# A change to a kernel

A Trainium2 kernel in raw Bass. Each change is traced through the code before it is run; then its result is given, and at the end why.

## The inputs

The reference program's inputs, by name, type and shape:

~~~text
x: float32 [128, 128, 256]
ctx_1024: float32 [128, 128, 256]
mask_1x1xSxS2_ik1: int32 [1, 1, 128, 128]
L0_attn_Wq: float32 [256, 256]
L0_attn_bq: float32 [256]
L0_attn_Wk: float32 [256, 256]
L0_attn_bk: float32 [256]
L0_attn_Wv: float32 [256, 256]
L0_attn_bv: float32 [256]
L0_attn_Wo: float32 [256, 256]
L0_attn_bo: float32 [256]
L0_xattn_wq_w: float32 [256, 256]
L0_xattn_wq_b: float32 [256]
L0_xattn_wk_w: float32 [256, 256]
L0_xattn_wk_b: float32 [256]
L0_xattn_wv_w: float32 [256, 256]
L0_xattn_wv_b: float32 [256]
L0_xattn_wo_w: float32 [256, 256]
L0_xattn_wo_b: float32 [256]
L0_ffn_W_fc: float32 [1024, 256]
L0_ffn_ln_w: float32 [1024]
L0_ffn_ln_b: float32 [1024]
L0_ffn_W_proj: float32 [256, 1024]
~~~

## The kernel

This version passes the check below. Parts that the changes do not touch are left out, as marked.

~~~python
from contextlib import ExitStack
import concourse.bass as bass
from concourse import mybir
F32, F16, BF16, I32 = mybir.dt.float32, mybir.dt.float16, mybir.dt.bfloat16, mybir.dt.int32
ALU = mybir.AluOpType
ACT = mybir.ActivationFunctionType
AX = mybir.AxisListType
P = 128
B, S, D = 128, 128, 256
H = 16
HD = D // H
F = 1024
G = 4
NG = B // G
T = G * S
KT = D // P
# ... lines 17 to 23 stand in the diff
BLOCKS = S // VW
WS = 8.0
SHIFT = WS * WS
EXP_SCALE = 1.0 / (HD ** 0.5 * SHIFT)
LN_EPS = 1e-5
GAMMA_EPS = 1e-6
MASKED = 1e-9
NEG = -1e30
# ... lines 32 to 39 stand in the diff
                 xWq, xbq, xWk, xbk, xWv, xbv, xWo, xbo, Wfc, lnw, lnb, Wp):
        self.x, self.ctx, self.mask = x, ctx, mask
        self.weights = [sWq, sWk, sWv, sWo, xWq, xWk, xWv, xWo]
        self.qk_biases = [sbq, sbk, xbq, xbk]
        self.v_biases, self.o_biases = [sbv, xbv], [sbo, xbo]
        self.Wfc, self.lnw, self.lnb, self.Wp = Wfc, lnw, lnb, Wp
class Shared:
    def __init__(self, sb):
        self.WT = sb("WT", [P, 8, 2, KT, D], F16)
        self.wfcT = sb("wfcT", [P, KT, F], F16)
        self.wpT = sb("wpT", [P, FT, D], F16)
        self.bcol = sb("bcol", [P, 4, KT])
        self.boB = sb("boB", [P, 2, D])
        self.lnwc = sb("lnwc", [P, FT])
        self.s2B = sb("s2B", [P, D])
        self.c2B = sb("c2B", [P, D])
        self.ident = sb("ident", [P, P])
        self.ident16 = sb("ident16", [P, P], F16)
        self.pick = sb("pick", [P, 2, P], BF16)
        self.sel = sb("sel", [P, FT // 2, KT], F16)
# ... lines 60 to 67 left out
    sb = lambda name, shape, dt=F32: stack.enter_context(nc.sbuf_tensor(name, shape, dt))
    ps = lambda name, shape, dt=F32: stack.enter_context(nc.psum_tensor(name, shape, dt))
    sem = lambda name: program.enter_context(nc.semaphore(name))
    return sb, ps, sem
def wait(engine, sem, count):
    if not isinstance(count, int) or count > 0:
        engine.wait_ge(sem, count)
# ... lines 75 to 77 left out
        sb, _, _ = allocators(nc, stack, stack)
# ... lines 79 to 153 left out
def setup(nc, program, ins, sh):
    WT, wfcT, wpT, bcol, boB, c2B, s2B = sh.WT, sh.wfcT, sh.wpT, sh.bcol, sh.boB, sh.c2B, sh.s2B
    ident, ident16, pick, mhalf = sh.ident, sh.ident16, sh.pick, sh.mhalf
    maskB, maskBT, maskcT, cntL, mfloor = sh.maskB, sh.maskBT, sh.maskcT, sh.cntL, sh.mfloor
    with ExitStack() as stack:
        sb, ps, sem = allocators(nc, stack, program)
# ... lines 160 to 162 left out
        wpT32 = sb("wpT32", [P, FT, D])
        lnb_col = sb("lnb_col", [P, FT])
        bv_col = sb("bv_col", [P, 2 * KT])
        bvB = sb("bvB", [P, 2, 2 * KT, P], F16)
        lnB = sb("lnB", [P, FT, P])
        ones = sb("ones", [P, P])
        asum = sb("asum", [P, 2])
        thr = sb("thr", [P, 2])
        nthr = sb("nthr", [P, 2])
        cntW = sb("cntW", [P, 1])
        imask = sb("imask", [P, S], I32)
        maskc = sb("maskc", [P, S])
        maskc2 = sb("maskc2", [P, 2, 2, HALF])
        ident2 = sb("ident2", [P, 2, 2, HALF])
        wnat = sb("wnat", [P, 8, KT, D])
        bank = ps("setup_bank", [P, 8, 512])
        w_in = [sem("w_in%d" % n) for n in range(8)]
        f_in, bias_in, lnb_in, lnw_in, mask_in = sem("f_in"), sem("bias_in"), sem("lnb_in"), sem("lnw_in"), sem("mask_in")
        zeroed, consts = sem("zeroed"), sem("consts")
        w_T, w_hi, w_lo = sem("w_T"), sem("w_hi"), sem("w_lo")
        abs_done, total_done, gamma_done, thr_done = sem("abs_done"), sem("total_done"), sem("gamma_done"), sem("thr_done")
        neg_done, tern_done = sem("neg_done"), sem("tern_done")
        fc_T, fc_out, pj_T, pj_out = sem("fc_T"), sem("fc_out"), sem("pj_T"), sem("pj_out")
        lnb_done, c2_mm, c2_done = sem("lnb_done"), sem("c2_mm"), sem("c2_done")
        dup_done, m_mm, m_out = sem("dup_done"), sem("m_mm"), sem("m_out")
        m_done, mc_done, cnt_done = sem("m_done"), sem("mc_done"), sem("cnt_done")
        scaled, bv_split, bo_mm, bo_done = sem("scaled"), sem("bv_split"), sem("bo_mm"), sem("bo_done")
        ORDER = (SQ, SK, SO, XO, SV, XQ, XK, XV)
        TURN = (6, 7, 0, 1, 2, 3, 4, 5)
        PROJECTION = (6, 0)
        def load_weights(sp):
            for n, w in enumerate(ORDER):
                sp.dma_start(wnat[:, w], ins.weights[w].rearrange("(m p) i -> p m i", p=P)).then_inc(w_in[n], 16)
            sp.dma_start(fnat[:, 0], ins.Wfc.rearrange("(t p) d -> p t d", p=P)).then_inc(f_in, 16)
            sp.dma_start(fnat[:, 1], ins.Wp.rearrange("(t p) h -> p t h", p=P)).then_inc(f_in, 16)
            sp.dma_start(lnb_col[:, :], ins.lnb.rearrange("(t p) -> p t", p=P), allow_slow_non_contiguous=True).then_inc(lnb_in, 16)
        def load_small(act):
            act.dma_start(imask[:, :], ins.mask[0, 0]).then_inc(mask_in, 16)
# ... lines 201 to 207 stand in the diff
        def constants(pool):
            nc.gpsimd.memset(sh.sel[:, :, :], 0.0).then_inc(zeroed, 1)
            for t in (ident, ident16):
                nc.gpsimd.memset(t[:, :], 0.0).then_inc(zeroed, 1)
            nc.gpsimd.memset(mhalf[:, :], -0.5).then_inc(zeroed, 1)
# ... lines 213 to 216 left out
            for t in (ident, ident16):
                nc.gpsimd.affine_select(out=t[:, :], in_=t[:, :], compare_op=ALU.not_equal, fill=1.0,
                                        base=0, pattern=[[-1, P]], channel_multiplier=1).then_inc(consts, 1)
            for r in range(2):
# ... lines 221 to 227 stand in the diff
            for n, w in enumerate(ORDER):
# ... lines 229 to 236 stand in the diff
            for n, wo in enumerate((SO, XO)):
                for m, (a, wp) in enumerate(SPLITS):
                    for kt in range(KT):
                        last = nc.tensor.matmul(bank[:, 0, n * D:(n + 1) * D], bvB[:, a, n * KT + kt], WT[:, wo, wp, kt],
                                                start=(m == 0 and kt == 0), stop=(m == 2 and kt == KT - 1))
            last.then_inc(bo_mm, 1)
        def weights_high(act):
            for n, w in enumerate(ORDER):
                act.wait_ge(w_T, n + 1)
                nc.scalar.activation(WT[:, w, HI], bank[:, TURN[n], :].rearrange("p (k o) -> p k o", k=KT),
                                     ACT.Copy, scale=WS).then_inc(w_hi, 1)
            act.wait_ge(scaled, 1)
        def mask_parts(dve):
# ... lines 250 to 253 left out
            dve.wait_ge(mc_done, 1)
            nc.vector.tensor_reduce(cntW[:, :], maskc[:, :], AX.X, ALU.add).then_inc(cnt_done, 1)
            dve.wait_ge(consts, 2)
            for n in range(2):
                half = slice(HALF * n, HALF * (n + 1))
# ... lines 259 to 265 stand in the diff
            last.then_inc(bv_split, 1)
            dve.wait_ge(bv_split, 1)
            for c in range(2 * KT):
                last = nc.vector.tensor_tensor(bvB[:, LO, c], bv_col[:, c:c + 1].broadcast_to([P, P]), bvB[:, HI, c], ALU.subtract)
            last.then_inc(bv_split, 1)
            for n, w in enumerate(ORDER):
                dve.wait_ge(w_hi, n + 1)
                nc.vector.scalar_tensor_tensor(WT[:, w, LO].rearrange("p k o -> p (k o)"), bank[:, TURN[n], :], WS,
                                               WT[:, w, HI].rearrange("p k o -> p (k o)"),
                                               ALU.mult, ALU.subtract).then_inc(w_lo, 1)
            dve.wait_ge(bo_mm, 1)
            nc.vector.scalar_tensor_tensor(boB[:, :, :].rearrange("p n d -> p (n d)"), bank[:, 0, :], 1.0 / WS,
                                           boB[:, :, :].rearrange("p n d -> p (n d)"), ALU.mult, ALU.add).then_inc(bo_done, 1)
        def ternary(dve):
            for n in range(2):
                half = slice(HALF * n, HALF * (n + 1))
                for h in range(2):
                    nc.vector.tensor_copy(pick[half, h, HALF * h:HALF * (h + 1)], ident[half, half])
            dve.wait_ge(cnt_done, 1)
            nc.vector.tensor_scalar(mfloor[:, :], cntW[:, :], 0.0, NEG, ALU.is_le, ALU.mult).then_inc(cnt_done, 1)
            for jq in range(4):
                for block in range(BLOCKS):
                    nc.vector.tensor_scalar(cntL[VW * jq:VW * (jq + 1), block:block + 1], cntW[VW * block:VW * (block + 1), :], WS, None,
                                            ALU.mult).then_inc(cnt_done, 1)
            dve.wait_ge(cnt_done, 2)
            nc.vector.tensor_scalar(mfloor[:, :], mfloor[:, :], MASKED * HD ** 0.5 * SHIFT, None, ALU.add).then_inc(cnt_done, 1)
            dve.wait_ge(m_mm, 1)
            nc.vector.tensor_copy(maskcT[:, :], bank[:, 5, 0:S])
            for n, to in enumerate((maskB, maskBT)):
                for h in range(2):
                    at = (2 * n + h) * S
# ... lines 297 to 299 left out
            nc.vector.tensor_scalar(thr[:, :], bank[:, 0, 0:2], 1.0 / (F * D), GAMMA_EPS, ALU.mult, ALU.add).then_inc(gamma_done, 1)
# ... lines 301 to 305 left out
            for n in range(2):
                nc.vector.tensor_scalar(neg[:, n], fnat[:, n], nthr[:, n:n + 1], None, ALU.is_lt).then_inc(neg_done, 1)
                dve.wait_ge(neg_done, n + 1)
                nc.vector.scalar_tensor_tensor(fnat[:, n], fnat[:, n], thr[:, n:n + 1], neg[:, n],
                                               ALU.is_gt, ALU.subtract).then_inc(tern_done, 1)
        def ternary_out(dve):
            for kt in range(KT):
                dve.wait_ge(fc_T, kt + 1)
                nc.vector.tensor_copy(wfcT[:, kt].rearrange("p (a h) -> p a h", a=2), bank[:, 2 * kt:2 * kt + 2, :]).then_inc(fc_out, 1)
        def mask_products(pe):
            pe.wait_ge(w_lo, 8)
            pe.wait_ge(dup_done, 2)
            nc.tensor.transpose(bank[:, 5, 0:S], maskc[:, :], ident[:, :])
            for n, (rows, cols) in enumerate(((ident2, maskc), (maskc2, ident))):
                for h in range(2):
                    at = (2 * n + h) * S
# ... lines 322 to 324 left out
            pe.wait_ge(bo_done, 1)
            nc.tensor.matmul(bank[:, 0, 0:2], ones[:, :], asum[:, :], start=True, stop=True).then_inc(total_done, 1)
# ... lines 327 to 351 left out
        def projection_out(act):
            for to in (wpT32, wpT):
                for half in range(2):
                    act.wait_ge(pj_T, half + 1)
                    nc.scalar.activation(to[:, 4 * half:4 * half + 4, :].rearrange("p (a t) d -> p a (t d)", a=2),
                                         bank[:, PROJECTION[half]:PROJECTION[half] + 2, :], ACT.Copy).then_inc(pj_out, 1)
# ... lines 358 to 387 left out
        prep.consts, prep.w_lo, prep.bo_done = consts, w_lo, bo_done
        return prep
class Chain:
    def __init__(self, name, sb, sem, first_weight):
# ... lines 392 to 405 left out
        self.qk = sb(n + "_qk", [P, 4, KT, T], F16)
        self.stk = sb(n + "_stk", [P, 2, 2, FT // 2, KT, T], F16)
        self.vals = sb(n + "_vals", [P, G * H * VC + VW - VC])
        self.mx = sb(n + "_mx", [P, G * H])
        self.negm = sb(n + "_negm", [P, G * H], F16)
        self.negmT = sb(n + "_negmT", [H, T], F16)
# ... lines 412 to 426 left out
        self.stacked = sem(n + "_stacked")
# ... lines 428 to 432 left out
        self.m_in = sem(n + "_m_in")
# ... lines 434 to 447 left out
def attention(nc, program, ins, sh, x2_dram, prep):
# ... lines 449 to 451 left out
    with ExitStack() as stack:
        sb, ps, sem = allocators(nc, stack, program)
# ... lines 454 to 465 left out
        ue = sb("ue", [P, BLOCKS, G, QUADS, HD + 1])
# ... lines 467 to 478 left out
        class Slot:
            def __init__(self, a, b, ga, gb, ra, rb):
                self.a, self.b, self.ga, self.gb, self.ra, self.rb = a, b, present(ga), present(gb), ra % 2, rb % 2
                self.go, self.gt = present(ga - 1), present(ga + 1)
                self.gq, self.gl = present(gb + 1), present(gb + 2)
        def slots(program, first, last):
            for n in range(first, last):
                i = n // 2 - 2
                program(Slot(crs, slf, i - 2, i, i, i) if n % 2 else Slot(slf, crs, i, i - 3, i, i + 1))
# ... lines 488 to 496 stand in the diff
                sp.dma_start(to.rearrange("p a b k s -> p (a b k) s"), split[:, :, :, :].rearrange("p a b d -> p (a b d)"),
                             transpose=True).then_inc(done, 16)
            def turn_context():
                if a.cross and s.gt is not None:
                    sp.wait_ge(cs_lo, s.gt + 1)
                    wait(sp, crs.v_mm, 2 * s.gt - 2)
                    turn(xs, chl[:, 1 - s.ra], c_turned)
            def turn_input():
                if s.gt is not None:
                    sp.wait_ge(a.xs_lo, s.gt + 1)
                    if a.cross:
                        wait(sp, crs.qk_mm, 4 * s.gt - 2)
                    else:
                        wait(sp, slf.v_mm, 2 * s.gt - 2)
                    turn(xs, a.xhl[:, (1 - s.ra) % a.rings], a.x_turned)
            def stacks(*blocks):
                if s.gq is not None:
                    for block in blocks:
                        stack_rows(sp, b, s.gq, 1 - s.rb, block)
            def load():
# ... lines 517 to 521 left out
                elif s.gt is not None and present(s.gt + 1) is not None:
# ... lines 523 to 525 left out
            def store():
                if a.cross and s.go is not None:
                    x2_group = x2_groups[s.go]
                    sp.wait_ge(crs.y_ready, s.go + 1)
                    sp.dma_start(x2_group, xn[:, :, :]).then_inc(stored, 16)
# ... lines 531 to 539 stand in the diff
            turn_input()
            stacks(2)
            maxima()
            store()
            load()
        def pool_slot(pool, s, bias_done=None):
            a, b = s.a, s.b
            def low(out, src, hi, hi_ready, lo_ready, count):
                pool.wait_ge(hi_ready, count)
                nc.gpsimd.tensor_tensor(out, src, hi, ALU.subtract).then_inc(lo_ready, 1)
            def low_outputs(ch, g, kt):
                if g is not None:
                    low(ahl[:, LO, kt], attT[:, kt], ahl[:, HI, kt], ch.a_hi, ch.a_lo, 2 * g + kt + 1)
            def low_context():
                if a.cross and s.gt is not None:
                    low(xs[:, LO], cin[:, :, :], xs[:, HI], cs_hi, cs_lo, s.gt + 1)
            def low_norm():
                if s.gt is not None:
                    low(xs[:, LO], xn[:, :, :], xs[:, HI], a.xs_hi, a.xs_lo, s.gt + 1)
            def residual():
                if s.go is not None:
                    pool.wait_ge(a.op_out, s.go + 1)
                    if not a.cross:
                        wait(pool, crs.xb_ready, s.go)
                    nc.gpsimd.tensor_tensor(xn[:, :, :] if a.cross else crs.src[:, :, :], xn[:, :, :], a.xb[:, 1 - s.ra],
                                            ALU.add).then_inc(a.y_ready, 1)
            def biased():
                if s.gt is not None:
# ... lines 568 to 571 left out
                    nc.gpsimd.tensor_tensor(a.xb[:, 1 - s.ra], a.src[:, :, :], sh.boB[:, a.which:a.which + 1, :].broadcast_to([P, G, D]),
                                            ALU.add).then_inc(a.xb_ready, 1)
            def deviations():
                if s.gl is not None:
                    pool.wait_ge(b.var_ready, s.gl + 1)
                    wait(pool, b.xn_ready, s.gl)
# ... lines 578 to 585 left out
            low_outputs(b, s.gb, 0)
            deviations()
        def act_slot(s):
            act = nc.scalar
            a, b = s.a, s.b
            def tile(n):
                if s.gq is not None:
                    act.wait_ge(b.qk_mm, 4 * s.gq + n + 1)
                    if n == 0:
                        wait(act, b.stacked, 16 * STACK_DMAS * s.gq)
                    act.activation(b.qk[:, 1 + n // 2, n % 2], pbank[:, n % 2], ACT.Identity,
                                   bias=sh.bcol[:, 2 * b.which + n // 2, n % 2:n % 2 + 1]).then_inc(b.qk_hi, 1)
            def exps(p):
                if s.gb is not None:
                    if p == 0 and s.go is not None:
                        act.wait_ge(a.pv_done, 4 * s.go + 4)
                    if p > 2 and p % 2:
                        act.wait_ge(b.pv_done, 4 * s.gb + (p - 3) // 2 + 1)
                    act.wait_ge(b.st_mm, 8 * s.gb + p + 1)
                    act.activation(prob[:, p % 3], ebank[:, :, :], ACT.Exp, scale=EXP_SCALE).then_inc(b.exp_done, 1)
            def split_outputs(ch, g, kt):
                if g is not None:
                    act.wait_ge(ch.aT_ready, 2 * g + kt + 1)
                    act.activation(ahl[:, HI, kt], attT[:, kt], ACT.Copy).then_inc(ch.a_hi, 1)
            def normalise(*batches):
                if s.gt is not None:
                    if 0 in batches:
                        act.wait_ge(a.nmr_ready, s.gt + 1)
                        if a.cross:
                            wait(act, slf.y_ready, s.gt + 1)
                        else:
                            wait(act, stored, 16 * s.gt - 64)
# ... lines 618 to 621 left out
            def split_norm():
                if s.gt is not None:
# ... lines 624 to 626 left out
                    else:
                        wait(act, crs.x_turned, 16 * s.gt - 32)
                    act.activation(xs[:, HI], xn[:, :, :], ACT.Copy).then_inc(a.xs_hi, 1)
            def split_context():
                if a.cross and s.gt is not None:
                    act.wait_ge(c_loaded, 16 * s.gt + 16)
                    act.wait_ge(slf.x_turned, 16 * min(s.gt + 3, NG) if isinstance(s.gt, int) else 16 * s.gt + 48)
                    act.activation(xs[:, HI], cin[:, :, :], ACT.Copy).then_inc(cs_hi, 1)
            def products_out():
                if s.go is not None:
# ... lines 637 to 639 left out
                    elif a.cross:
                        wait(act, slf.y_ready, min(s.go + 3, NG))
                        wait(act, stored, 16 * s.go)
                    else:
                        wait(act, stored, 16 * s.go - 32)
                    act.activation(xn[:, :, :].rearrange("p b d -> p (b d)"), pbank[:, :, :].rearrange("p a d -> p (a d)"),
                                   ACT.Copy, scale=1.0 / WS).then_inc(a.op_out, 1)
            def values_out(n):
                if s.ga is not None:
                    act.wait_ge(a.v_mm, 2 * s.ga + n + 1)
                    act.activation(a.vals[:, 2 * n * H * VC:2 * (n + 1) * H * VC].rearrange("p (a c) -> p a c", c=VC)[:, :, 0:HD],
                                   pbank[:, n].rearrange("p (a d) -> p a d", d=HD), ACT.Copy).then_inc(a.v_ready, 1)
# ... lines 652 to 658 stand in the diff
                    act.wait_ge(earg_ready, s.ga + 1)
                    act.activation(ew[:, :, :, :].rearrange("p t b q -> p (t b q)"), ew[:, :, :, :].rearrange("p t b q -> p (t b q)"), ACT.Exp, scale=HD ** -0.5).then_inc(ew_ready, 1)
            split_context()
            tile(0)
            tile(1)
# ... lines 664 to 683 left out
        def dve_slot(s):
            dve = nc.vector
            a, b = s.a, s.b
            def maximum(m):
                if s.ga is not None:
                    dve.wait_ge(a.s_mm, 8 * s.ga + m + 1)
# ... lines 690 to 692 left out
            def tile(n):
                if s.gq is not None:
                    dve.wait_ge(b.qk_hi, 4 * s.gq + n + 1)
                    dve.scalar_tensor_tensor(b.qk[:, 3 * (n // 2), n % 2], pbank[:, n % 2],
                                             sh.bcol[:, 2 * b.which + n // 2, n % 2:n % 2 + 1],
                                             b.qk[:, 1 + n // 2, n % 2], ALU.add, ALU.subtract).then_inc(b.qk_lo, 1)
            def masked_values():
                if s.gb is not None and b.cross:
                    dve.wait_ge(ew_ready, s.gb + 1)
                    dve.tensor_tensor(ue[:, :, :, :, HD].rearrange("p t b q -> p t (b q)"), ew[:, :, :, :].rearrange("p t b q -> p t (b q)"),
                                      sh.cntL[:, :].unsqueeze(2).broadcast_to([P, BLOCKS, G * QUADS]), ALU.mult).then_inc(ecnt_ready, 1)
                    for n in range(2):
                        dve.wait_ge(u_mm, 2 * s.gb + n + 1)
# ... lines 706 to 709 left out
            def outputs(ch, g, qd):
                if g is None:
                    return
                if qd:
                    dve.wait_ge(ch.ao_ready, 4 * g + qd)
                elif s.go is not None:
                    dve.wait_ge(a.ao_ready, 4 * s.go + 4)
                dve.wait_ge(ch.pv_done, 4 * g + qd + 1)
                dve.transpose(obank[:, 1], obank[:, 0]).then_inc(ch.o_turned, 1)
                dve.wait_ge(ch.o_turned, 4 * g + qd + 1)
                o = obank[:, 1].rearrange("p (b t c) -> p b t c", b=G, t=BLOCKS)[:, :, :, 0:HD + 1]
                if ch.cross:
# ... lines 722 to 724 left out
                    dve.tensor_tensor(o, o, ue[:, :, :, qd, :].rearrange("p t b c -> p b t c"), ALU.add).then_inc(ch.den_ready, 1)
                    dve.wait_ge(ch.den_ready, 4 * g + qd + 1)
                num, den = o[:, :, :, 0:HD], o[:, :, :, HD]
                recs = rec[:, qd].rearrange("p (b t) -> p b t", b=G)
                dve.reciprocal(recs, den).then_inc(ch.rec_ready, 1)
                dve.wait_ge(ch.rec_ready, 4 * g + qd + 1)
                kt, side = divmod(qd, 2)
                to = att[:, kt].rearrange("p (b t c) -> p b t c", b=G, t=BLOCKS)[:, :, :, HD * side:HD * (side + 1)]
                dve.tensor_tensor(to, num, recs.unsqueeze(3).broadcast_to([P, G, BLOCKS, HD]), ALU.mult).then_inc(ch.ao_ready, 1)
            def turn_att(ch, g, kt):
                if g is not None:
                    dve.wait_ge(ch.ao_ready, 4 * g + 2 * kt + 2)
                    dve.transpose(attT[:, kt], att[:, kt]).then_inc(ch.aT_ready, 1)
            def negate():
                if s.ga is not None:
                    dve.wait_ge(a.max_done, 8 * s.ga + 8)
# ... lines 741 to 744 left out
            def masked_arguments():
                if s.ga is not None and a.cross:
                    dve.wait_ge(m_turned, s.ga + 1)
                    dve.tensor_scalar(ew[:, :, :, :].rearrange("p t b q -> p (t b q)"), sbank[:, 1, 0:BLOCKS * G * QUADS], 0.0, MASKED * HD ** 0.5, ALU.min, ALU.add).then_inc(earg_ready, 1)
            def moments():
                if s.gl is not None:
# ... lines 751 to 762 left out
                    wait(dve, b.nmr_ready, s.gl)
# ... lines 764 to 779 left out
            outputs(b, s.gb, 1)
            turn_att(b, s.gb, 0)
            maximum(6)
            outputs(b, s.gb, 2)
# ... lines 784 to 787 left out
        def pe_slot(s):
            pe = nc.tensor
            a, b = s.a, s.b
            def add_mask(bank, mask):
                for h in range(2):
                    for r in range(2):
                        rows = slice(HALF * r, HALF * (r + 1))
                        pe.matmul(bank[:, r].rearrange("p (b s) -> p b s", b=G), sh.pick[rows, h], mask[rows, h].unsqueeze(1).broadcast_to([HALF, G, S]), start=(h == 0), stop=False, skip_group_check=True)
            def scores(m):
                if s.ga is None:
                    return
                g, eight = divmod(m, 2)
                if m == 0:
                    pe.wait_ge(a.stacked, 16 * STACK_DMAS * (s.ga + 1))
                    if a.cross:
                        pe.wait_ge(slf.mT_out, min(s.ga + 3, NG) if isinstance(s.ga, int) else s.ga + 3)
                    else:
                        wait(pe, crs.mT_out, s.ga - 2)
                        wait(pe, earg_ready, s.ga - 2)
                else:
                    pe.wait_ge(a.max_done, 8 * s.ga + m)
                if a.cross:
# ... lines 810 to 816 stand in the diff
            def shifted(p):
# ... lines 818 to 824 stand in the diff
                    pe.wait_ge(ue_ready, 2 * s.gb + 2)
                if b.cross:
# ... lines 827 to 833 stand in the diff
            def weighted(qd):
                if s.gb is None:
                    return
                pe.wait_ge(b.exp_done, 8 * s.gb + 2 * qd + 2)
                if qd:
                    pe.wait_ge(b.o_turned, 4 * s.gb + qd)
                elif s.go is not None:
                    pe.wait_ge(a.o_turned, 4 * s.go + 4)
                else:
# ... lines 843 to 849 stand in the diff
            def tile(n):
                if s.gq is None:
                    return
                if n == 0:
                    pe.wait_ge(b.x_turned, 16 * (s.gq + 1))
                    if s.gq == 0 and not b.cross:
                        pe.wait_ge(prep.w_lo, 8)
                if n < 2:
                    if s.gb is not None:
                        pe.wait_ge(b.v_ready, 2 * s.gb + n + 1)
                    elif s.ga is not None:
                        pe.wait_ge(a.qk_lo, 4 * s.ga + 4)
                else:
                    pe.wait_ge(b.qk_lo, 4 * s.gq + n - 1)
                if n == 2 and b.cross:
                    pe.wait_ge(c_turned, 16 * (s.gq + 1))
                moving = chl[:, 1 - s.rb] if n > 1 and b.cross else b.xhl[:, (1 - s.rb) % b.rings]
                for k, (part, wp) in enumerate(SPLITS):
                    for kt in range(KT):
                        last = pe.matmul(pbank[:, n % 2].rearrange("p (b s) -> p b s", b=G), sh.WT[:, (b.wq, b.wk)[n // 2], wp, kt, n % 2 * P:(n % 2 + 1) * P],
# ... lines 870 to 877 left out
            def products(*batches):
                if s.go is None:
                    return
                for g in batches:
                    if g == 0:
                        pe.wait_ge(a.a_lo, 2 * s.go + 2)
                        if s.gq is not None:
                            pe.wait_ge(b.qk_lo, 4 * s.gq + 4)
# ... lines 886 to 888 left out
            def values(*batches):
                if s.ga is None:
                    return
                for g in batches:
                    if g == 0:
                        if s.go is not None:
                            pe.wait_ge(a.op_out, s.go + 1)
                        elif s.gq is not None:
                            pe.wait_ge(b.qk_lo, 4 * s.gq + 4)
# ... lines 898 to 901 left out
            def turn_maxima():
                if s.ga is None:
                    return
                pe.wait_ge(a.negm_ready, s.ga + 1)
                for g in range(G):
                    last = pe.transpose(sbank[0:H, 0, g * S // 2:(g + 1) * S // 2].bitcast(F16), a.negm[:, g * H:(g + 1) * H], sh.ident16[:, :])
                last.then_inc(a.mT_ready, 1)
                if a.cross:
                    for jq in range(4):
                        for block in range(BLOCKS):
                            at = block * G * QUADS
                            last = pe.matmul(sbank[VW * jq:VW * (jq + 1), 1, at:at + G * QUADS], sh.ident16[:, VW * block:VW * (block + 1)],
                                             a.negm[:, :].rearrange("p (b r q c) -> p r c b q", r=2, q=QUADS, c=2)[:, jq % 2, jq // 2], start=True, stop=True, skip_group_check=True)
                    last.then_inc(m_turned, 1)
            def masked_values():
                if s.ga is None or not a.cross:
                    return
# ... lines 919 to 925 stand in the diff
                    if block % 2:
                        last.then_inc(u_mm, 1)
            tile(0)
            tile(1)
# ... lines 930 to 962 left out
        def prime_queries(dve, ring, consts):
            dve.wait_ge(consts, 4)
            dve.tensor_copy(slf.stk[:, ring, 1], sh.sel[:, :, :].unsqueeze(3).broadcast_to([P, FT // 2, KT, T])).then_inc(primed, 1)
        def prime(dve, ch):
            dve.memset(ch.vals[:, G * H * VC:], 0.0).then_inc(primed, 1)
            dve.memset(ch.vals[:, 0:G * H * VC].rearrange("p (a c) -> p a c", c=VC)[:, :, HD:VC], WS).then_inc(primed, 1)
        def prime_cross(dve):
            for ring in range(2):
                dve.tensor_copy(crs.stk[:, ring, 1], sh.sel[:, :, :].unsqueeze(3).broadcast_to([P, FT // 2, KT, T])).then_inc(primed, 1)
# ... lines 972 to 978 left out
def ffn(nc, program, sh, x2_dram, out, before):
# ... lines 980 to 984 left out
    with ExitStack() as stack:
        sb, ps, sem = allocators(nc, stack, program)
# ... lines 987 to 1027 left out
        def sp_body(sp, i):
            for half in range(2):
                k = 2 * i + half
                n = k + 1
                if here(n):
                    sp.wait_ge(xlo_ready, n + 1)
                    wait(sp, h_mm, 8 * (n - 1))
# ... lines 1035 to 1044 left out
        def pool_body(i):
            pool = nc.gpsimd
            for half in range(2):
                k = 2 * i + half
                n, q = k + 1, k - 1
                if here(n):
# ... lines 1051 to 1053 left out
                    wait(pool, xn_ready, 2 * n)
                    pool.tensor_tensor(rstd[:, :], ve[:, :], sh.mhalf[:, :], ALU.pow).then_inc(rstd_ready, 1)
                if here(q):
# ... lines 1057 to 1059 left out
                    wait(pool, y_ready, 4 * (q - 1))
                    pool.tensor_tensor(hrstd[:, 1 - half], hve[:, :], sh.mhalf[:, :], ALU.pow).then_inc(hrstd_ready, 1)
                if here(n):
                    pool.wait_ge(xhi_ready, n + 1)
                    pool.tensor_tensor(xs[:, LO], xn[:, :, :], xs[:, HI], ALU.subtract).then_inc(xlo_ready, 1)
# ... lines 1065 to 1068 left out
                if here(n):
                    pool.wait_ge(xlo_ready, n + 1)
                    wait(pool, base_ready, n - 1)
                    pool.tensor_tensor(xc[:, 1 - half], src[:, 1 - half], sh.c2B[:, :].unsqueeze(1).broadcast_to([P, G, D]),
                                       ALU.add).then_inc(xc_ready, 1)
        def act_body(i):
            act = nc.scalar
            for half in range(2):
                k = 2 * i + half
                n, q = k + 1, k - 1
                for s in range(STEPS):
                    if here(q):
                        act.wait_ge(gT_ready, 8 * q + s + 1)
                        wait(act, y_mm, 8 * (q - 1) + s + 1)
                        if s == 0 and isinstance(q, int) and q == 0:
                            act.wait_ge(before.stored, 16 * NG)
                        act.activation(ghl[:, HI, s], tbk[:, TURN_BANK[s]], ACT.Copy, scale=sh.lnwc[:, s:s + 1]).then_inc(ghi_ready, 1)
                    if here(k):
                        act.wait_ge(h_mm, 8 * k + s + 1)
                        if s == 0:
                            wait(act, gT_ready, 8 * (k - 1))
                            wait(act, hmv_ready, 4 * (k - 1))
                        act.activation(hid[:, half, s // 2, s % 2 * HF:(s % 2 + 1) * HF], hbk[:, s % 2], ACT.Gelu).then_inc(hid_ready, 1)
                    if s in (2, 3) and here(n):
                        if s == 2:
                            act.wait_ge(nmr_ready, n + 1)
                            wait(act, xlo_ready, n)
# ... lines 1096 to 1098 left out
                    if s == 3 and here(n):
                        act.wait_ge(xn_ready, 2 * (n + 1))
                        wait(act, x_turned, 16 * n)
                        act.activation(xs[:, HI], xn[:, :, :], ACT.Copy).then_inc(xhi_ready, 1)
                    if s == 3 and here(q):
                        act.wait_ge(hnmr_ready, q + 1)
                        wait(act, stored[1 - half], 16 * (q // 2) if isinstance(q, int) else 16 * (i - 1 + half))
# ... lines 1106 to 1108 left out
        def dve_body(i):
# ... lines 1110 to 1117 left out
            for half in range(2):
                k = 2 * i + half
                n, q, f = k + 1, k - 1, k - 2
                for s in range(STEPS):
# ... lines 1122 to 1143 left out
                    if s == 2 and here(q):
                        dve.wait_ge(hrstd_ready, q + 1)
                        wait(dve, shift_ready, q)
                        dve.scalar_tensor_tensor(hnmr[:, :], hmv[:, 1 - half, :, 0], -1.0, hrstd[:, 1 - half], ALU.mult, ALU.mult).then_inc(hnmr_ready, 1)
                    if here(q):
                        dve.wait_ge(ghi_ready, 8 * q + s + 1)
                        dve.scalar_tensor_tensor(ghl[:, LO, s], tbk[:, TURN_BANK[s]], sh.lnwc[:, s:s + 1], ghl[:, HI, s],
                                                 ALU.mult, ALU.subtract).then_inc(glo_ready, 1)
# ... lines 1152 to 1155 left out
        def pe_body(i):
            pe = nc.tensor
            def second(q, t):
                pe.wait_ge(glo_ready, 8 * q + t + 1)
                for b in range(G):
                    if t == 0 and b % 2 == 0:
                        wait(pe, y_ready, 4 * (q - 1) + b + 2)
# ... lines 1163 to 1167 left out
            for half in range(2):
                k = 2 * i + half
                n, q, f = k + 1, k - 1, k - 2
                for s in range(STEPS):
                    if here(q):
                        if s == 0:
                            pe.wait_ge(hid_ready, 8 * (q + 1))
                        wait(pe, glo_ready, 8 * q + s - (2 if s > 2 else (5 if s == 2 else 1)))
# ... lines 1176 to 1180 left out
                    if here(k):
                        if s == 0:
                            pe.wait_ge(x_turned, 16 * (k + 1))
                        wait(pe, hid_ready, 8 * k + s - 1)
# ... lines 1185 to 1218 left out
    arrays, aps = {}, []
# ... lines 1220 to 1227 left out
~~~

## The check

Each version is built for the chip and then run in the instruction-level simulator with its race detector on. The run must end, and the outputs must be finite and agree with the reference within bounds. A version can fail by a data race, a semaphore race, a deadlock, NaN or inf, wrong values, a read of memory that it has not written, or a refusal by the build. The simulator fills memory that was never written with NaN and refuses most reads of bytes that still belong to an earlier tile. The race detector takes semaphore waits and drains, with what follows from them, as order. Queue order serves between TensorE's matmuls and transposes, except in the row-tile case below; on another engine it does not order a compute instruction's write after an earlier compute instruction's read, whatever the distance. It also counts as data races, when nothing orders them, two engines on one PSUM bank and 32-partition quadrant, reads included; two matmuls from different row tiles of one tiling mode into one bank and quadrant; and two Pool instructions in which different Q7 cores both read or both write the same 16 partitions, the cores being counted from each operand's start partition. A wait on an engine's compute instruction covers its earlier compute instructions. Most reads of SBUF or PSUM bytes last written under another tensor's name are refused, padding included.

## Change 1, to the kernel above

~~~diff
--- before.py
+++ after.py
@@ -17,7 +17,7 @@
 FT = F // P
 PAIRS = H // 2
 HALF = 64
-STACK = 3 * HD
+STEP = HALF // HD
 QUADS = H // 4
 VW = 32
 VC = HD + 1
@@ -32,8 +32,7 @@
 HI, LO = 0, 1
 SPLITS = ((HI, HI), (LO, HI), (HI, LO))
 SQ, SK, SV, SO, XQ, XK, XV, XO = range(8)
-STACK_DMAS = 3 * FT
-SHIFTED = STACK + FT
+STACK_DMAS = 3 * FT // 2 + 1
 PREPARED = 18944
 class Inputs:
     def __init__(self, x, ctx, mask, sWq, sbq, sWk, sbk, sWv, sbv, sWo, sbo,
@@ -201,7 +200,8 @@
             for n, b in enumerate(ins.qk_biases):
                 act.dma_start(bcol[:, n], b.rearrange("(m p) -> p m", p=P), allow_slow_non_contiguous=True).then_inc(bias_in, 16)
             for n, b in enumerate(ins.v_biases):
-                act.dma_start(bv_col[:, n * KT:(n + 1) * KT], b.rearrange("(m p) -> p m", p=P), allow_slow_non_contiguous=True).then_inc(bias_in, 16)
+                for m in range(KT):
+                    act.dma_start(bv_col[:, n * KT + m:n * KT + m + 1], b[P * m:P * (m + 1)].rearrange("(s j d) -> j s d", s=2, j=4), allow_slow_non_contiguous=True).then_inc(bias_in, 16)
             for n in range(2):
                 act.dma_start(boB[:, n], ins.o_biases[n].partition_broadcast(P)).then_inc(bias_in, 16)
             act.dma_start(sh.lnwc[:, :], ins.lnw.rearrange("(t p) -> p t", p=P), allow_slow_non_contiguous=True).then_inc(lnw_in, 16)
@@ -221,7 +221,7 @@
                 if r:
                     pool.wait_ge(consts, 3)
                 nc.gpsimd.affine_select(out=sh.sel[:, :, :], in_=sh.sel[:, :, :], compare_op=ALU.not_equal, fill=SHIFT,
-                                        base=-(HALF * r + STACK), pattern=[[-1, FT // 2], [-FT // 2, KT]],
+                                        base=-(HALF * r + STEP - 1), pattern=[[-2 * STEP, FT // 2], [-STEP * FT, KT]],
                                         channel_multiplier=1).then_inc(consts, 1)
         def turn_weights(pe):
             pe.wait_ge(consts, 2)
@@ -229,8 +229,10 @@
                 pe.wait_ge(w_in[n], 16)
                 for mt in range(KT):
                     for kt in range(KT):
-                        last = nc.tensor.transpose(bank[:, TURN[n], kt * D + mt * P:kt * D + (mt + 1) * P],
-                                                   wnat[:, w, mt, kt * P:(kt + 1) * P], ident[:, :])
+                        features = wnat[:, w, mt, kt * P:(kt + 1) * P]
+                        if w in (SO, XO):
+                            features = features.rearrange("p (s j d) -> p j s d", s=2, j=4)
+                        last = nc.tensor.transpose(bank[:, TURN[n], kt * D + mt * P:kt * D + (mt + 1) * P], features, ident[:, :])
                 last.then_inc(w_T, 1)
             pe.wait_ge(bv_split, 2)
             pe.wait_ge(w_lo, 4)
@@ -259,7 +261,7 @@
                 nc.vector.tensor_copy(maskc2[:, n], maskc[:, half].unsqueeze(1).broadcast_to([P, 2, HALF]))
                 nc.vector.tensor_copy(ident2[:, n], ident[:, half].unsqueeze(1).broadcast_to([P, 2, HALF])).then_inc(dup_done, 1)
         def weights_low(dve):
-            dve.wait_ge(bias_in, 16 * 8)
+            dve.wait_ge(bias_in, 16 * 10)
             nc.vector.tensor_scalar(bcol[:, :, :], bcol[:, :, :], WS, None, ALU.mult).then_inc(scaled, 1)
             for c in range(2 * KT):
                 last = nc.vector.tensor_copy(bvB[:, HI, c], bv_col[:, c:c + 1].broadcast_to([P, P]))
@@ -488,9 +490,12 @@
         def stack_rows(sp, ch, g, ring, block):
             parts, done, count = ((slice(1, 3), ch.qk_hi, 4), (slice(0, 3, 2), ch.qk_lo, 2), (slice(1, 4, 2), ch.qk_lo, 4))[block]
             sp.wait_ge(done, 4 * g + count)
-            for j in range(FT):
-                rows, to = slice(HD * j, HD * j + HD), HALF * (j // 2 % 2) + HD * block
-                sp.dma_start(ch.stk[to:to + HD, ring, :, 2 * (j % 2) + j // 4], ch.qk[rows, parts]).then_inc(ch.stacked, 16)
+            for j in range(FT // 2):
+                rows = slice(2 * HD * j, 2 * HD * (j + 1))
+                sp.dma_start(ch.stk[block::STEP, ring, :, j], ch.qk[rows, parts]).then_inc(ch.stacked, 16)
+            if block == 0:
+                sp.dma_start(ch.stk[STEP - 1::2 * STEP, ring, 0].rearrange("p j k t -> p (j k) t"),
+                             ch.stk[2 * STEP - 1::2 * STEP, ring, 1, 0, 0:1].broadcast_to([H, FT, T])).then_inc(ch.stacked, 16)
         def sp_slot(sp, s):
             a, b = s.a, s.b
             def turn(split, to, done):
@@ -531,9 +536,8 @@
             def maxima():
                 if s.ga is not None:
                     sp.wait_ge(a.mT_out, s.ga + 1)
-                    for r in range(2):
-                        sp.dma_start(a.stk[HALF * r + STACK:HALF * r + SHIFTED, s.ra, 0].rearrange("p j k t -> p (j k) t"),
-                                     a.negmT[FT * r:FT * (r + 1), :].unsqueeze(1).broadcast_to([FT, FT, T])).then_inc(a.m_in, 16)
+                    sp.dma_start(a.stk[STEP - 1::2 * STEP, s.ra, 0].rearrange("p j k t -> p (j k) t"),
+                                 a.negmT[:, :].unsqueeze(1).broadcast_to([H, FT, T])).then_inc(a.m_in, 16)
             turn_context()
             stacks(0)
             stacks(1)
@@ -652,7 +656,7 @@
             def maxima_in():
                 if s.ga is not None:
                     act.wait_ge(a.mT_ready, s.ga + 1)
-                    wait(act, a.m_in, 32 * s.ga)
+                    wait(act, a.m_in, 16 * s.ga)
                     act.activation(a.negmT[:, :], sbank[0:H, 0, 0:T // 2].bitcast(F16), ACT.Copy).then_inc(a.mT_out, 1)
             def masked_weights():
                 if a.cross and s.ga is not None:
@@ -810,7 +814,7 @@
                     add_mask(sbank, sh.maskB)
                 for j in range(4):
                     for r in range(2):
-                        rows = slice(HALF * r, HALF * r + STACK)
+                        rows = slice(HALF * r, HALF * (r + 1))
                         last = pe.matmul(sbank[:, r, j * S:(j + 1) * S], a.stk[rows, s.ra, 0, j, eight, g * S:(g + 1) * S],
                                          a.stk[rows, s.ra, 1, j, eight, g * S:(g + 1) * S], start=not a.cross, stop=True, skip_group_check=True)
                 last.then_inc(a.s_mm, 1)
@@ -818,7 +822,7 @@
                 if s.gb is None:
                     return
                 if p == 0:
-                    pe.wait_ge(b.m_in, 32 * (s.gb + 1))
+                    pe.wait_ge(b.m_in, 16 * (s.gb + 1))
                 if p:
                     pe.wait_ge(b.exp_done, 8 * s.gb + p)
                 elif b.cross:
@@ -827,7 +831,7 @@
                     add_mask(ebank, sh.maskBT)
                 for g in range(G):
                     for r in range(2):
-                        rows = slice(HALF * r, HALF * r + SHIFTED)
+                        rows = slice(HALF * r, HALF * (r + 1))
                         last = pe.matmul(ebank[:, r, g * S:(g + 1) * S], b.stk[rows, s.rb, 1, p % 4, p // 4, g * S:(g + 1) * S],
                                          b.stk[rows, s.rb, 0, p % 4, p // 4, g * S:(g + 1) * S], start=not b.cross, stop=True, skip_group_check=True)
                 last.then_inc(b.st_mm, 1)
@@ -843,7 +847,7 @@
                     wait(pe, b.o_turned, 4 * s.gb)
                 for g in range(G):
                     for jq in range(4):
-                        at = (g * H + 8 * (qd // 2) + 2 * jq + qd % 2) * VC
+                        at = (g * H + 4 * qd + jq) * VC
                         last = pe.matmul(obank[VW * jq:VW * (jq + 1), 0, g * S:(g + 1) * S], b.vals[:, at:at + VW],
                                          prob[:, (2 * qd + jq // 2) % 3, jq % 2, g * S:(g + 1) * S], start=True, stop=True, skip_group_check=True)
                 last.then_inc(b.pv_done, 1)
@@ -919,7 +923,7 @@
                 pe.wait_ge(a.v_ready, 2 * s.ga + 2)
                 for block in range(BLOCKS):
                     for jq in range(4):
-                        heads = a.vals[:, 0:G * H * VC].rearrange("p (b k j s c) -> p j (b k) s c", b=G, k=KT, s=2, c=VC)[:, jq, :, :, 0:HD]
+                        heads = a.vals[:, 0:G * H * VC].rearrange("p (b k s j c) -> p j (b k) s c", b=G, k=KT, s=2, c=VC)[:, jq, :, :, 0:HD]
                         at = block % 2 * D
                         last = pe.matmul(ebank[VW * jq:VW * (jq + 1), block // 2, at:at + D], sh.maskcT[:, VW * block:VW * (block + 1)],
                                          heads, start=True, stop=True, skip_group_check=True)
~~~

### Trace

1. The hunks, in order.
 - Constants: `STACK`=48 and `SHIFTED`=56 go; `STEP = HALF // HD` = 4 comes. `STACK_DMAS` goes from 24 to 3*8//2+1 = 13.
 - `load_small`: two DMAs per value bias, permuted into `bv_col`; semaphore `bias_in`.
 - `constants`: new base and pattern for `sel`.
 - `turn_weights`: permuted columns of `wnat` for SO and XO into `bank`.
 - `weights_low`: `bias_in` wait 128 to 160.
 - `stack_rows`: four strided DMAs per block plus one extra in block 0, on `stk` and `stacked`.
 - `maxima`: one DMA of 16 rows; `m_in` 16 per group. `maxima_in` and `shifted` wait accordingly.
 - `scores` and `shifted`: contraction rows 64r..64r+63 instead of 48 and 56 rows.
 - `weighted` and `masked_values`: new head order in `vals`.

2. Bias count. The loops issue 4 for `qk_biases`, 2*KT = 4 for `v_biases` and 2 for `boB`: 10 DMAs, 160. `dve.wait_ge(bias_in, 16 * 10)` matches. The source of each new DMA is [4,2,16] and the destination [128,1], 128 elements each. Whether the builder takes the differing shapes is not decided by a printed line.

3. Head order. `qk` rows 32j..32j+31 of tile kt hold heads 8kt+2j and 8kt+2j+1. `ch.stk[block::STEP, ring, :, j]` sends source row 16s+d to partition 64s+4d+block. So half r of slot j, kt is head 8kt+2j+r. In `weighted`, p = 2qd+jq//2 and r = jq%2; with qd = 2kt+side this gives j = 2side+jq//2, hence head 8kt+4side+jq. The new `4 * qd + jq` equals that. For qd=3, jq=1 it is 13 = 8+4+1. `masked_values` with "(b k s j c)" picks 8k+4s+j, the same.

4. Output weights. `attT[:, kt]` row 32jq+16side+d now carries natural feature 64side+16jq+d. The rearrange "(s j d) -> j s d" on SO and XO columns puts exactly that feature at position (j,s,d), and the `bv_col` DMAs use the same permutation. This closes. The moving or stationary view for the transpose has three free dims (4,2,16) on one partition axis, which is a legal element walk along the partition.

5. Selector. `base=-(HALF*r+3)`, pattern [-8,4],[-32,2]: SHIFT sits where p = 64r+3+8(j+4kt). For r=0 these are 3, 11, ..., 59; for r=1, 67 to 123. `maxima` writes `negmT` row h to partition 3+8h, so h = 8r+4kt+j. The old layout put `negmT[FT*r+e]` against selector column j+4kt with e=j+4kt, the same order. `turn_maxima` picks 8r+2q+c with q=2kt+side and c=jq//2, which is 8r+4kt+j. Consistent.

6. Counts. `stack_rows` issues 4+1, 4 and 4 DMAs: 13 per group, so `16 * STACK_DMAS * (s.ga + 1)` is 208, then 416, the full totals. `maxima` issues one DMA; waits of `16 * (s.gb + 1)` and `16 * s.ga` agree.

7. Does the extra DMA race? It writes side 0 of rows 3::8 with zeros read from side 1 of rows 7::8. Its source is primed by `prime_queries` or `prime_cross` on DVE. It waits for `qk_hi` at 4g+4; PE's `tile(2)` waits `qk_lo` at 4g+1 from DVE first, so DVE instructions before that one are covered. Where the priming calls stand is left out. The later `maxima` write follows `mT_out`, behind `mT_ready`, `negm_ready`, the scores and the full `stacked` count. The zero is thus in place for the scores and replaced afterwards.

8. Are all 64 contraction rows written? For r=0 the partitions are 0..63. Blocks 0, 1 and 2 fill residues 0, 1 and 2 modulo 4 on both sides. Residue 3 modulo 4 is partitions 3, 7, 11, 15, ..., 63. Side 1 of all 128 partitions is written by `slf.stk[:, ring, 1]` and `crs.stk[:, ring, 1]`. Side 0 of 3, 11, ..., 59 is written by the zero DMA, since `STEP - 1::2 * STEP` is 3::8, and later by `maxima`.

9. Who writes side 0 of partitions 7, 15, ..., 127? Not the block DMAs, because `stacks` is only called for 0, 1 and 2. Not the zero DMA, which names 7::8 only as a source and only in side 1. Not `maxima`, nor the priming copies, which name side 1. No printed line writes them in either ring.

10. Were they read before? The old `SHIFTED` rows were 64r..64r+55, and 56..63 of each half were outside both matmuls. Side 0 rows 48..55 came from `maxima`. So the old kernel needed no initial value for unused rows. The diff adds none.

11. Does a zero on side 1 save it? `scores(0)` of the first self group runs `a.stk[rows, s.ra, 0, j, eight, ...]` with rows 0:64 and reads partition 7 of side 0. The selector there is 0, but 0 times NaN is NaN, so it does not save an unwritten row. If `stk` lies where a freed setup tensor stood (`wnat` alone is 16 KiB per partition, and `stk` is 32 KiB per chain), the bytes carry another tensor's name and the read is refused. The exact addresses depend on allocation lines left out.

12. Other points. The two halves still write separate banks `sbank[:, 0]` and `sbank[:, 1]`, so the row-tile rule of the Trainium skill's PSUM page on one bank and quadrant is not touched. The strided partition steps stand in dim 0 of a DMA pattern, and the skill's DMA page objects to partition steps in later dims.

13. Forecast. Counts, permutations and ordering close. The certain fault is the widened contraction over 16 partitions of side 0 that nobody writes, met at the first `scores(0)` on every schedule. It should show as a read of unwritten or foreign bytes.

Verdict before the run: it reads memory that it has not written, or goes out of bounds (chance of passing: 7 in 100).

### Result

The version was refused by the build.

~~~text
ValueError: Unable to balance aps with more than 3 dims for APs bv_col and in_L0_attn_bv with shapes [128, 1, 1, 1] and [4, 2, 16, 1]; aps [[4, 128], [1, 1], [1, 1], [1, 1]] and [[16, 4], [64, 2], [1, 16], [1, 1]]
  line 1229, in kernel: decoder_layer_kernel(nc, Inputs(*aps), out)
  line 108, in decoder_layer_kernel: @block.scalar
  line 110, in _: prep.load_small(act)
  line 204, in load_small: act.dma_start(bv_col[:, n * KT + m:n * KT + m + 1], b[P * m:P * (m + 1)].rearrange("(s j d) -> j s d", s=2, j=4), allow_slow_non_contiguous=True).then_inc(bias_in, 16)
~~~

## Trying a fix

The build stops at line 204 in `load_small`. The change gave the DMA of one `bv_col` column a source rearranged to `(j, s, d)`. The message lists the destination as [128, 1, 1, 1] and the source as [4, 2, 16, 1] with steps 16, 64, 1: equal element counts, but four listed dims that it cannot balance. Each head is 16 contiguous values, so one DMA per head, from `HD * h` to partition 32j+16s, needs no permuting view or later partition step. That makes 4+32+2 = 38 DMAs, so the wait must be 608.

Steps 9 and 11 name a second gap: the widened matmuls read side 0 of partitions 7::8, which no printed line writes. A second zero DMA supplies them, and `STACK_DMAS` becomes 14.

~~~diff
--- before.py
+++ after.py
@@ -33,5 +33,5 @@
 SPLITS = ((HI, HI), (LO, HI), (HI, LO))
 SQ, SK, SV, SO, XQ, XK, XV, XO = range(8)
-STACK_DMAS = 3 * FT // 2 + 1
+STACK_DMAS = 3 * FT // 2 + 2
 PREPARED = 18944
 class Inputs:
@@ -201,6 +201,7 @@
                 act.dma_start(bcol[:, n], b.rearrange("(m p) -> p m", p=P), allow_slow_non_contiguous=True).then_inc(bias_in, 16)
             for n, b in enumerate(ins.v_biases):
-                for m in range(KT):
-                    act.dma_start(bv_col[:, n * KT + m:n * KT + m + 1], b[P * m:P * (m + 1)].rearrange("(s j d) -> j s d", s=2, j=4), allow_slow_non_contiguous=True).then_inc(bias_in, 16)
+                for h in range(H):
+                    m, to = h // 8, VW * (h % 4) + HD * (h // 4 % 2)
+                    act.dma_start(bv_col[to:to + HD, n * KT + m:n * KT + m + 1], b[HD * h:HD * (h + 1)].rearrange("(m p) -> p m", p=HD), allow_slow_non_contiguous=True).then_inc(bias_in, 16)
             for n in range(2):
                 act.dma_start(boB[:, n], ins.o_biases[n].partition_broadcast(P)).then_inc(bias_in, 16)
@@ -262,5 +263,5 @@
                 nc.vector.tensor_copy(ident2[:, n], ident[:, half].unsqueeze(1).broadcast_to([P, 2, HALF])).then_inc(dup_done, 1)
         def weights_low(dve):
-            dve.wait_ge(bias_in, 16 * 10)
+            dve.wait_ge(bias_in, 16 * 38)
             nc.vector.tensor_scalar(bcol[:, :, :], bcol[:, :, :], WS, None, ALU.mult).then_inc(scaled, 1)
             for c in range(2 * KT):
@@ -495,6 +496,7 @@
                 sp.dma_start(ch.stk[block::STEP, ring, :, j], ch.qk[rows, parts]).then_inc(ch.stacked, 16)
             if block == 0:
-                sp.dma_start(ch.stk[STEP - 1::2 * STEP, ring, 0].rearrange("p j k t -> p (j k) t"),
-                             ch.stk[2 * STEP - 1::2 * STEP, ring, 1, 0, 0:1].broadcast_to([H, FT, T])).then_inc(ch.stacked, 16)
+                for row in (STEP - 1, 2 * STEP - 1):
+                    sp.dma_start(ch.stk[row::2 * STEP, ring, 0].rearrange("p j k t -> p (j k) t"),
+                                 ch.stk[2 * STEP - 1::2 * STEP, ring, 1, 0, 0:1].broadcast_to([H, FT, T])).then_inc(ch.stacked, 16)
         def sp_slot(sp, s):
             a, b = s.a, s.b
~~~

Each bias DMA now has [16, 1] on both sides, and the 38 completions match the wait. The extra zero DMA stands behind the same `qk_hi` wait as the block 0 DMAs and writes before the full `stacked` count, so all 64 contraction rows hold finite values. Risks left: the build has not yet accepted the strided zero DMAs or the permuted transposes, and the order behind the priming copies likely rests on left-out calls. Chance of passing: 66 in 100.

The patched version was refused by the build.

~~~text
AssertionError: matmul: the stationary operand (lhsT) lowers to [[4096, 128], [16, 4], [64, 2], [1, 16]], which must be a [K, M] pattern with exactly one free dimension (got 4 dims including the partition dim); slice or rearrange lhsT so its free dims merge (the compiler back end: "RHS AP can only have one free dimension")
  line 1231, in kernel: decoder_layer_kernel(nc, Inputs(*aps), out)
  line 140, in decoder_layer_kernel: @block.tensor
  line 142, in _: prep.turn_weights(pe)
  line 236, in turn_weights: last = nc.tensor.transpose(bank[:, TURN[n], kt * D + mt * P:kt * D + (mt + 1) * P], features, ident[:, :])
~~~

### A second try, on top of the first

The first fault is gone: the build now gets past `load_small` and stops in `turn_weights`, a refusal that the first one hid. No simulation yet tests the zero DMA.

The change hands `nc.tensor.transpose` a `features` view rearranged to `(j, s, d)` for SO and XO. It is the stationary operand, and the message shows free dims [16, 4], [64, 2], [1, 16] where one is allowed. Step 4 of the trace accepted that view wrongly. These dims cannot merge, and pieces of 16 columns would start outputs off the multiples of 32 partitions. So the columns must already lie permuted in `wnat`. Loading by row tile m, column tile k and half s gives [128, 4, 16] on both sides: eight DMAs per output weight, so those two waits become 128. The transposes take plain slices again.

~~~diff
--- before.py
+++ after.py
@@ -192,5 +192,13 @@
         def load_weights(sp):
             for n, w in enumerate(ORDER):
-                sp.dma_start(wnat[:, w], ins.weights[w].rearrange("(m p) i -> p m i", p=P)).then_inc(w_in[n], 16)
+                if w in (SO, XO):
+                    for m in range(KT):
+                        for h in range(2 * KT):
+                            k, s = divmod(h, 2)
+                            to = wnat[:, w, m, k * P:(k + 1) * P].rearrange("p (j s d) -> p j s d", j=4, s=2)[:, :, s]
+                            features = ins.weights[w][m * P:(m + 1) * P, h * HALF:(h + 1) * HALF]
+                            sp.dma_start(to, features.rearrange("p (j d) -> p j d", j=4)).then_inc(w_in[n], 16)
+                else:
+                    sp.dma_start(wnat[:, w], ins.weights[w].rearrange("(m p) i -> p m i", p=P)).then_inc(w_in[n], 16)
             sp.dma_start(fnat[:, 0], ins.Wfc.rearrange("(t p) d -> p t d", p=P)).then_inc(f_in, 16)
             sp.dma_start(fnat[:, 1], ins.Wp.rearrange("(t p) h -> p t h", p=P)).then_inc(f_in, 16)
@@ -228,11 +236,9 @@
             pe.wait_ge(consts, 2)
             for n, w in enumerate(ORDER):
-                pe.wait_ge(w_in[n], 16)
+                pe.wait_ge(w_in[n], 16 * 2 * KT * KT if w in (SO, XO) else 16)
                 for mt in range(KT):
                     for kt in range(KT):
-                        features = wnat[:, w, mt, kt * P:(kt + 1) * P]
-                        if w in (SO, XO):
-                            features = features.rearrange("p (s j d) -> p j s d", s=2, j=4)
-                        last = nc.tensor.transpose(bank[:, TURN[n], kt * D + mt * P:kt * D + (mt + 1) * P], features, ident[:, :])
+                        last = nc.tensor.transpose(bank[:, TURN[n], kt * D + mt * P:kt * D + (mt + 1) * P],
+                                                   wnat[:, w, mt, kt * P:(kt + 1) * P], ident[:, :])
                 last.then_inc(w_T, 1)
             pe.wait_ge(bv_split, 2)
~~~

Column 32j+16s+d of each `wnat` tile now holds feature 64s+16j+d, the order in `attT` and `bv_col`, and the transposes see one free dim. Eight DMAs per output weight meet the wait of 128 and write disjoint columns. Risks are a left-out wait on `w_in`, the strided stack DMAs, and the order of the zero DMAs behind the left-out priming calls. Chance of passing: 68 in 100.

The patched version passed the check.

The run confirms that both refused forms are gone and that the counts 608, 128 and 14 hold; it was not on a chip. The patch cures the two build faults. It gives up the single load of each output weight, takes sixteen loads per value bias where the change had two, and blanks rows 7::8 for every group, though by the printed lines once per ring of each chain would do. No run tested that blanking alone. "must already lie permuted in `wnat`" is too strong: a permuted copy elsewhere would do.

## Why change 1 failed

By the first message, a DMA's two access patterns have to be balanced in at most three dims, counted after matching and with the trailing dim: a contiguous run that both sides share, or else a single element. The weight loads of the second try have [128, 4, 16] on both sides, their runs of 16 being the third dim, and were accepted. The load before the change, `b.rearrange("(m p) -> p m", p=P)`, walked only p and m and so stayed inside that limit.

The second refusal has its own rule, also from its message: a matmul's stationary operand is a [K, M] pattern with exactly one free dimension, and a transpose passes its input as that operand. Before the change the input was a plain slice of `wnat`, one contiguous run per partition. That a view is a legal element walk along a partition does not make it a legal stationary operand. Both rules act while the kernel is being traced, before any simulation.

On a chip. The build refuses this version, so no program exists and nothing reaches a chip.

The trace in hindsight. Step 2 reached the line of the first refusal, counted "128 elements each" and left open whether the builder takes the shapes; step 13 did not carry that into the forecast. Writing out both sides' steps would have shown a source that cannot collapse, beside an original load with two dims.

Step 4 closed the same DMAs on their permutation alone, and called the transpose's view "a legal element walk along the partition". The second run refused that view. The question to ask was which operand of the matmul it becomes, and how many free dims that operand may have.

Step 13 called the unwritten rows the certain fault, met at the first `scores(0)` on every schedule; the build refusals come before any schedule is run. The gap of steps 8 to 11 stands by the printed lines: side 0 of partitions 7, 15, ..., 127 had no printed writer while the matmuls read all 64 rows. No run shows it, since the patched version writes those rows and no version without that write reached the simulator. The permutations of steps 3 and 4 and the counts of step 6 hold.

To carry over. When a change permutes an operand with a rearrange, write its access pattern as step and count pairs, merge what merges, and hold the dims left against the limit of the instruction that takes it: for a DMA both sides after matching, at most three with the trailing run or single element included, and for a stationary operand one free dim. Equal element counts do not show that the builder accepts them.
